# A change to a kernel

A Trainium2 kernel in raw Bass. Each change is traced through the code before it is run; then its result is given, and at the end why.

## The inputs

The reference program's inputs, by name, type and shape:

~~~text
x: float32 [12500, 64]
src: int32 [400000]
dst: int32 [400000]
edge_attr_64: float32 [400000, 64]
edge_weight1: float32 [400000, 1]
L0_gnn_Wl: float32 [64, 64]
L0_gnn_bl: float32 [64]
L0_gnn_Wn: float32 [64, 64]
L0_gnn_bn: float32 [64]
L1_gnn_W1: float32 [64, 64]
L1_gnn_as1: float32 [4, 16]
L1_gnn_ad1: float32 [4, 16]
L1_gnn_ae1: float32 [4, 16]
L1_gnn_We1: float32 [64, 1]
L1_gnn_b1: float32 [64]
L1_gnn_W2: float32 [64, 64]
L1_gnn_as2: float32 [4, 16]
L1_gnn_ad2: float32 [4, 16]
L1_gnn_ae2: float32 [4, 16]
L1_gnn_We2: float32 [64, 1]
L1_gnn_b2: float32 [64]
L1_gnn_gamma: float32 [64]
L1_gnn_beta: float32 [64]
~~~

## The kernel

This version passes the check below. Parts that the changes do not touch are left out, as marked.

~~~python
import concourse.bass as bass
from concourse import mybir
from contextlib import ExitStack
P = 128
N = 12500
E = 400000
D = 64
H, C = 4, 16
CHUNK = E // P
G = 25
GROUPS = CHUNK // G
NP, NJ = 128, 98
FULL = 112
TAIL = N - (NP - 1) * NJ
RUN = 7
RUNS = NJ // RUN
ROUND = 12582912.0
PAIRS = GROUPS // 2
QUADS = GROUPS // 4
AHEAD = 4
PICKS = 3
# ... lines 22 to 28 stand in the diff
ROW = ACC + H
PROJ = ROW + H
# ... lines 31 to 34 left out
PARTS = len(IN_PARTS)
HALF = PAIRS // 2
LO = 128
# ... lines 38 to 44 left out
I32 = mybir.dt.int32
# ... lines 46 to 49 left out
AX = mybir.AxisListType
def along(ap, axis, count):
    shape = list(ap.shape)
    return ap.unsqueeze(axis).broadcast_to(shape[:axis] + [count] + shape[axis:])
def slices(sizes):
    ends = [sum(sizes[:c + 1]) for c in range(len(sizes))]
    return [slice(end - size, end) for end, size in zip(ends, sizes)]
# ... lines 57 to 62 stand in the diff
    return [c for c, J in enumerate(IN) if J.start <= j < J.stop][0]
# ... lines 64 to 73 left out
def node_rows(table, J):
    v = table[0:(NP - 1) * NJ].rearrange("(p j) c -> p j c", p=NP - 1)
    whole = [(slice(lo, hi), v[lo:hi, J, :]) for lo, hi in ((0, FULL), (FULL, NP - 1))]
    stop = min(J.stop, TAIL)
    if J.start >= stop:
        return [(p, J, rows) for p, rows in whole]
    base = (NP - 1) * NJ
    rest = table[base + J.start:base + stop, :].rearrange("(p j) c -> p j c", p=1)
    return [(p, J, rows) for p, rows in whole] + [(slice(NP - 1, NP), slice(J.start, stop), rest)]
class Memory:
    def __init__(self, nc, ctx, ins):
        def sb(name, shape, dt=F32):
            return ctx.enter_context(nc.sbuf_tensor(name, shape, dt))
        def dram(name, shape, dt=F32):
            return nc.dram_tensor(name, shape, dt).ap()
        self.ins = ins
        self.node_in = [ctx.enter_context(nc.semaphore(f"node_in{c}")) for c in range(PARTS)]
# ... lines 91 to 96 stand in the diff
        self.dst = dram("dst_ordered", (E,), I32)
        self.edge_w = dram("edge_w_ordered", (E,))
        self.edge_attr = dram("edge_attr_ordered", (D, CHUNK, P))
        self.relu_table = dram("relu_table", (NP * NJ, D))
# ... lines 101 to 106 left out
        self.ident = sb("ident", [P, P])
        self.ones = sb("ones", [P, P])
        self.head_mask = sb("head_mask", [D, H])
        self.before = sb("before", [P, P])
        self.unordered = sb("unordered", [1, 1], I32)
        self.w_edge = sb("w_edge", [D + 1, D])
# ... lines 113 to 115 left out
        self.place = [sb(f"place{i}", [D, PROJ]) for i in range(2)]
# ... lines 117 to 119 left out
        self.rows = sb("rows", [NP, 5, D])
# ... lines 121 to 124 left out
        self.through = sb("through", [ACC, P])
# ... lines 126 to 134 left out
        self.run_ids = sb("run_ids", [NP, RUNS], I32)
        self.node_ids = sb("node_ids", [NP, NJ], I32)
        self.stat = sb("stat", [P, 4, NJ])
        self.cols = sb("cols", [P, 8, D])
        self.chunk_tmp = sb("chunk_tmp", [P, 6, P])
# ... lines 140 to 146 stand in the diff
        self.aself = sb("aself", [NP, NJ, H])
# ... lines 148 to 150 left out
        self.row_idx = sb("row_idx", [1, P], I32)
        self.psum = ctx.enter_context(nc.psum_tensor("psum", [P, 4096], F32))
    def pieces(self, J):
        if J.stop <= CUT:
            v, J = self.h_nodes[:, :, :].rearrange("p j c -> p (j c)").bitcast(BF16), J
        else:
# ... lines 157 to 162 stand in the diff
        at = (NJ - CUT) * PIECES * ACC
        return [v.rearrange("p (b e) -> p b e", e=P) for v in (self.dst_hi[:, 0:n], self.dst_lo[:, 0:n], spare[:, at:at + n])][0:PICKS]
    def area(self, at, *shape, parts=P, dt=F32, of=None):
        size = 1
        for s in shape:
            size *= s
        v = (self.work if of is None else of)[0:parts, at:at + size]
        if dt is not F32:
            v = v.bitcast(dt)
        names = "abcd"[:len(shape)]
        if len(shape) > 1:
            v = v.rearrange("p (" + " ".join(names) + ") -> p " + " ".join(names),
                            **{n: s for n, s in zip(names, shape)})
        return v
# ... lines 177 to 183 left out
def run_halves(eng, first, between, second):
    for start, end, body in ((0, QHALF, first), (QHALF, QUADS, second)):
        with eng.Fori(start, end) as i:
            for q in range(AHEAD):
                body(q, 4 * i + q, i)
        if start == 0:
            between()
    second(0, 4 * QUADS, QUADS, last=True)
def alone(q):
    return q == 0
def tiles_of(q, last, whole):
    return whole if last or not alone(q) else whole - 1
def tiles_before(q, i, last, whole):
    return i * tiles_of(q, False, whole) + tiles_of(q, last, whole)
# ... lines 198 to 204 stand in the diff
            m.row_idx[0:1, start:start + LOADS], engines=[mybir.EngineType.SP], min_val=0, max_val=N - 1,
            skip_runtime_bounds_check_because="they are numbers of nodes")
        for e, node in enumerate(nodes):
            sp.dma_start(rows[start + e:start + e + 1, column, :], table[bass.ds(node, 1), :]).then_inc(done, 16)
def layer_norm(nc, dve, x, y, sq, stat, cols, std_wanted, std_ready, nth):
# ... lines 210 to 221 left out
    dve.wait_ge(std_ready, nth)
# ... lines 223 to 229 left out
def setup(nc, m, ctx):
    ins = m.ins
    sems = []
    def sem(name):
        sems.append(nc.alloc_semaphore(name=f"setup_{name}"))
        return sems[-1]
    weights_in = sem("weights_in")
    x_in = [sem(f"x_in{c}") for c in range(PARTS)]
# ... lines 238 to 353 left out
    ins = m.ins
# ... lines 355 to 362 left out
    dst, src = (m.area(k * CHUNK, CHUNK, dt=I32) for k in range(2))
    weight, rank = (m.area(k * CHUNK, CHUNK) for k in (2, 3))
    at = 4 * CHUNK
    lanes, same, later = (m.area(at + k * P, P) for k in range(3))
# ... lines 367 to 369 left out
    index, place = (m.area(at + k, 1, dt=U32) for k in range(2))
    dst_col, cursor, total, after, new = (m.area(at + 2 + k, 1) for k in range(5))
# ... lines 372 to 374 left out
    attr = m.area(at, P, parts=D)
# ... lines 376 to 379 left out
    ps_rows = m.psum[:, 1024:1024 + D]
# ... lines 381 to 526 left out
def message_edges(nc, m, ctx, unordered):
    ins = m.ins
    def sem(name):
        return ctx.enter_context(nc.semaphore(f"l0_{name}"))
    attr_in = [sem(f"attr_in{k}") for k in range(2)]
    gathered = m.gathered
    rows_in = sem("rows_in")
    projected = sem("projected")
    relued = sem("relued")
# ... lines 536 to 543 left out
    picks_in = sem("picks_in")
# ... lines 545 to 549 left out
    hot = sem("hot")
    counted = sem("counted")
    counts_closed = sem("counts_closed")
    totals_ready = sem("totals_ready")
    before_ready = sem("before_ready")
# ... lines 555 to 560 stand in the diff
    rows_g = [m.area(q * G * D, G, D) for q in range(AHEAD)]
    at = AHEAD * G * D
# ... lines 563 to 566 left out
    ew_all = m.area(at + CHUNK, CHUNK)
    at += 2 * D * W
# ... lines 569 to 582 stand in the diff
    dst_v = m.dst.rearrange("(p f) -> p f", p=P)
    row_v = m.src.rearrange("(p f) -> f p", p=P)
# ... lines 585 to 590 left out
    last = m.chunk_tmp[0:ACC, 2, :]
# ... lines 592 to 629 stand in the diff
                    more_rows(q, 0)
# ... lines 631 to 650 left out
        def _(pool):
            nc.gpsimd.iota(m.chunk_tmp[:, 5, :].bitcast(I32), pattern=[[1, LO]], base=0, channel_multiplier=0)
            nc.gpsimd.iota(m.run_ids[:, :], pattern=[[1, RUNS]], base=0, channel_multiplier=RUNS)
# ... lines 654 to 662 stand in the diff
                pool.wait_ge(counts_out, 32)
# ... lines 664 to 671 left out
        def _(pe):
# ... lines 673 to 678 left out
            nc.tensor.matmul(ps_w, m.ones[:, :], wsum, start=True, stop=True).then_inc(products_ready, 1)
# ... lines 680 to 703 stand in the diff
                    done = nc.tensor.matmul(ps_count, hi_hot[:, slot, t, :], lo_hot[:, slot, t, :],
                                            start=False, stop=close and t == G - 1)
# ... lines 706 to 718 stand in the diff
            def body(q, g, i, last=False):
                k = q % 2
# ... lines 721 to 728 stand in the diff
                act.wait_ge(stored[k], 16 * (2 * i + q // 2 + 1))
                nc.scalar.activation(rows_out[k], sums[k][:, :, 1:W].rearrange("p c g -> p g c"), ACT.Copy).then_inc(rows_ready, 1)
                act.wait_ge(rows_ready, g + 1)
                act.dma_start(out_v[:, bass.ds(g * G, G), :], rows_out[k]).then_inc(stored[k], 16)
            def between():
                act.wait_ge(counts_ready, 1)
                act.dma_start(m.counts[1:HI * LO + 1, :].rearrange("(p j) o -> p (j o)", p=HI), run_count).then_inc(counts_out, 16)
                act.dma_start(m.counts[0:1, :], zeros[0:1, 0:1]).then_inc(counts_out, 16)
                act.wait_ge(counts_out, 32)
                act.dma_start(count, m.counts[1:NP * NJ + 1, :].rearrange("(p j) o -> p (j o)", p=NP)).then_inc(ranges_in, 16)
                act.dma_start(start, m.counts[0:NP * NJ, :].rearrange("(p j) o -> p (j o)", p=NP)).then_inc(ranges_in, 16)
            act.wait_ge(zeros_ready, 1)
            act.dma_start(m.adst_edges[0:E].rearrange("(p k f) h -> p k (f h)", p=P, k=25),
# ... lines 742 to 748 stand in the diff
            act.wait_ge(stored[1], 16 * (PAIRS + 1))
        @blk.vector
        def _(dve):
# ... lines 752 to 758 left out
            dve.drain()
# ... lines 760 to 765 stand in the diff
            nc.vector.memset(m.keep[:, 0:1], 0.0)
# ... lines 767 to 783 left out
                                        m.heads[i][:, 3:4].broadcast_to([D, P]), ALU.mult)
            dve.drain()
            dve.sem_inc(parts_ready, 1)
            dve.wait_ge(lanes_ready, 1)
            nc.vector.tensor_copy(lanes, m.chunk_tmp[:, 5, :].bitcast(I32))
            nc.vector.tensor_single_scalar(ew_all.bitcast(I32), dst_all, LO.bit_length() - 1, ALU.logical_shift_right)
            dve.drain()
            nc.vector.tensor_copy(m.dst_hi[:, :], ew_all.bitcast(I32))
            dve.drain()
# ... lines 793 to 798 stand in the diff
                nc.vector.tensor_copy(m.c_edge[i][:, :], ps_c[:, i, :])
# ... lines 800 to 804 left out
            nc.vector.tensor_tensor(m.cont[:, 1:P], ps_ends[:, 0, 1:P], last[:, 0:P - 1], ALU.is_equal)
            nc.vector.tensor_tensor(m.through[:, :], ps_ends[:, 0, :], last, ALU.is_equal)
            dve.drain()
# ... lines 808 to 820 stand in the diff
                nc.vector.tensor_copy(terms[:, :, 0:1], sums[k][:, :, G:W]).then_inc(terms_free, 1)
            def make_hot(slot, group, nth):
                dve.wait_ge(counted, nth)
                nc.vector.tensor_tensor(hi_hot[:, slot], along(m.dst_hi[:, bass.ds(group * G, G)], 2, HI),
# ... lines 825 to 857 stand in the diff
                nc.vector.tensor_tensor(found, m.node_ids[:, :], start, ALU.subtract)
# ... lines 859 to 870 left out
                dve.drain()
# ... lines 872 to 878 stand in the diff
            dve.drain()
# ... lines 880 to 888 left out
class Projection:
    def __init__(self, nc, m, sem):
        at = 2 * NJ * ROW
# ... lines 892 to 907 left out
    def tensor(self, pe, rows, J, weight, cols):
        before = self.flips["pe"]
# ... lines 910 to 919 left out
        def multiply(b):
            pe.wait_ge(self.flipped_out, before + b + 1)
            lo, hi = batches[b]
            for j in range(lo, hi):
                last = self.nc.tensor.matmul(product[:, j // each, j % each, :], self.flipped[b % 2][:, j - lo, :], weight,
# ... lines 925 to 935 left out
        before = self.flips["act"]
        batches = self.batches(J)
        self.flips["act"] += len(batches)
        for b, (lo, hi) in enumerate(batches):
# ... lines 940 to 945 left out
class AttentionTable:
    def __init__(self, nc, m, sem, layer, projection, parts):
        self.nc, self.m, self.layer, self.projection, self.parts = nc, m, layer, projection, parts
        self.table = m.area(NJ * ROW, NJ, ROW, parts=NP)
# ... lines 950 to 952 left out
        self.first_in = sem("table_first_in")
# ... lines 954 to 963 stand in the diff
    def split_scalar(self, act):
        nc, m = self.nc, self.m
        act.wait_ge(self.part_ready, len(self.parts))
        if self.layer == 0:
# ... lines 968 to 990 stand in the diff
        product = self.projection.product(PROJ, J)
        table, aside, aself = self.table[:, J, :], m.aside[:, J, :], m.aself[:, J, :]
        nc.vector.tensor_copy(by_bank(table, J), product[:, :, :, 0:ROW])
        nc.vector.tensor_copy(by_bank(aside, J), product[:, :, :, ROW:PROJ]).then_inc(self.projection.product_taken, 1)
# ... lines 995 to 1007 left out
        for c, J in enumerate(self.parts):
# ... lines 1009 to 1015 left out
    def sync(self, sp):
        m = self.m
        for c, J in enumerate(self.parts):
            sp.wait_ge(self.part_ready, c + 1)
            sp.dma_start(m.att_table.rearrange("(p j) c -> p j c", p=NP)[:, J, :], self.table[:, J, :]).then_inc(self.out, 16)
        sp.dma_start(m.adst_table.rearrange("(p j) c -> p j c", p=NP), m.aside[:, :, :]).then_inc(self.out, 16)
        if self.layer == 0:
            sp.dma_start(m.h_aside, m.h_nodes[:, :, :].rearrange("p j c -> p (j c)")).then_inc(self.kept, 16)
        sp.wait_ge(self.starts_out, 16 * NJ)
        sp.wait_ge(self.first_in, 16)
        sp.dma_start(m.adst_edges[0:E].rearrange("(p f) h -> p f h", p=P)[:, 0, :], self.first).then_inc(self.first_out, 16)
        sp.wait_ge(self.out, 16 * (len(self.parts) + 1))
        sp.wait_ge(self.first_out, 16)
def message_nodes(nc, m, ctx):
    def sem(name):
        return ctx.enter_context(nc.semaphore(f"nodes_{name}"))
# ... lines 1032 to 1036 left out
    carry_ready = sem("carry_ready")
# ... lines 1038 to 1045 stand in the diff
    sq = m.area(0, NJ, D, parts=NP, of=m.stream)
# ... lines 1047 to 1050 left out
    with nc.Block() as blk:
# ... lines 1052 to 1062 left out
        def _(pe):
            pe.wait_ge(tail_ready, 1)
            nc.tensor.transpose(ps_tail, tail[:, 0:D], m.ident[:, :]).then_inc(tail_flipped, 1)
            pe.wait_ge(carry_ready, 1)
            nc.tensor.transpose(ps_carry, carry_t[0:D, :], m.ident[0:D, 0:D]).then_inc(carry_flipped, 1)
# ... lines 1068 to 1071 left out
        def _(act):
            for c, J in enumerate(IN):
                projection.scalar(act, J, ACT.Copy)
                standard_deviation(nc, act, m.stat, J, std_wanted, std_ready, c + 1)
                projection.scalar(act, J, ACT.Copy)
# ... lines 1077 to 1082 stand in the diff
            nc.vector.tensor_copy(tail[:, 0:D], last_sums[:, :, G]).then_inc(tail_ready, 1)
# ... lines 1084 to 1091 left out
            dve.sem_inc(carry_ready, 1)
# ... lines 1093 to 1102 stand in the diff
                x4 = by_bank(x, J)
# ... lines 1104 to 1109 left out
def attention_edges(nc, m, ctx, layer):
    ins = m.ins
    def sem(name):
        return ctx.enter_context(nc.semaphore(f"edges{layer}_{name}"))
    inputs_in = [sem(f"inputs_in{k}") for k in range(2)]
    gathered = m.gathered
    rows_in = sem("rows_in")
# ... lines 1117 to 1120 left out
    exps_ready = sem("exps_ready")
# ... lines 1122 to 1131 stand in the diff
        nonlocal at
# ... lines 1133 to 1139 left out
    rows_g = [take(G, ROW)] + [m.area(q * G * ROW, G, ROW, of=m.stream) for q in range(AHEAD - 1)]
# ... lines 1141 to 1152 left out
    chosen = take(RUN, ACC)
    terms = m.psum[:, 0:ACC * W].rearrange("p (c g) -> p c g", c=ACC)
    weights = m.psum[:, 1792:1792 + H * W].rearrange("p (h g) -> p h g", h=H)
    lane = m.chunk_tmp[:, 0:PICKS, :]
    hots = m.run_hots()
    ps_lane = m.psum[:, 2048:2048 + PICKS * P].rearrange("p (c e) -> p c e", c=PICKS)
    ps_rows = [m.psum[:, 2560 + c * 512:2560 + c * 512 + RUN * ACC].rearrange("p (r c) -> p r c", r=RUN) for c in range(PICKS)]
    src_v = m.src.bitcast(U32).rearrange("(p f) -> p f", p=P)
    row_v = m.src.rearrange("(p f) -> f p", p=P)
# ... lines 1162 to 1166 left out
    with nc.Block() as blk:
# ... lines 1168 to 1211 left out
        def _(pool):
            def body(q, g, i, last=False):
                pool.wait_ge(m.idx_in[q], 16 * (i + 1) + idx_loads(q, layer + 1))
                pool.wait_ge(used[q % 2], 2 * i + q // 2 + 1)
                pool.sem_inc(m.turn, 1)
                for t in range(tiles_of(q, last, FEW)):
                    pool.indirect_dma_start(rows_g[q][:, t, :], None, m.att_table,
                                            bass.IndirectOffsetOnAxis(m.idx[:, q, t:t + 1], 0)).then_inc(gathered[q], 16)
            run_quads(pool, body)
# ... lines 1221 to 1238 stand in the diff
                    spread_lane(g + 1)
# ... lines 1240 to 1247 left out
        def _(act):
            def lay_out(k, g, n):
# ... lines 1250 to 1253 left out
                nc.scalar.activation(adst_s[:, :, 1:W], adst_in[k].rearrange("p g h -> p h g"), ACT.Copy).then_inc(laid_out, 1)
            def body(q, g, i, last=False):
# ... lines 1256 to 1259 left out
                nc.scalar.activation(by_head(factors), along(args[:, 0, :, :], 2, HC), ACT.Exp).then_inc(exps_ready, 1)
# ... lines 1261 to 1265 left out
                nc.scalar.activation(rows_out[k][:, :, 0:ACC], sums[k][:, :, 1:W].rearrange("p c g -> p g c"),
                                     ACT.Copy).then_inc(rows_ready, 1)
                act.wait_ge(rows_ready, g + 1)
                act.dma_start(out_v[:, bass.ds(g * G, G), :], rows_out[k]).then_inc(stored[k], 16)
# ... lines 1270 to 1275 left out
        def _(dve):
# ... lines 1277 to 1287 left out
            dve.sem_inc(carries_ready, 1)
# ... lines 1289 to 1301 stand in the diff
                nc.vector.tensor_reduce(rows_g[q][:, FEW + c, 0:ACC], chosen.rearrange("p r c -> p c r"), AX.X, ALU.add)
                dve.drain()
            def body(q, g, i, ahead=2):
# ... lines 1305 to 1322 left out
                last = ahead == 0
                dve.wait_ge(gathered[q], 16 * (tiles_before(q, i, last, FEW) + tiles_earlier(q, layer)))
# ... lines 1325 to 1359 left out
    def sem(name):
        return ctx.enter_context(nc.semaphore(f"nodes{layer}_{name}"))
# ... lines 1362 to 1379 left out
    h_in = sem("h_in")
    projection = None if final else Projection(nc, m, sem)
    table = None if final else AttentionTable(nc, m, sem, layer + 1, projection, OUT)
# ... lines 1383 to 1396 left out
    def heads(v, width=HC):
# ... lines 1398 to 1579 left out
    ctx = ExitStack()
# ... lines 1581 to 1589 left out
        for layer in range(2):
# ... lines 1591 to 1602 left out
    place = _np.zeros((D, ACC), _np.float32)
# ... lines 1604 to 1608 left out
    ins = {}
    for name, a in arrays.items():
        ins[name] = nc.dram_tensor(f"in_{name}", a.shape, _mybir.dt.from_np(a.dtype), kind="ExternalInput").ap()
# ... lines 1612 to 1615 left out
~~~

## The check

Each version is built for the chip and then run in the instruction-level simulator with its race detector on. The run must end, and the outputs must be finite and agree with the reference within bounds. A version can fail by a data race, a semaphore race, a deadlock, NaN or inf, wrong values, a read of memory that it has not written, or a refusal by the build. The simulator fills memory that was never written with NaN and refuses most reads of bytes that still belong to an earlier tile.

## Change 1, to the kernel above

~~~diff
--- before.py
+++ after.py
@@ -22,7 +22,11 @@
 FEW = G - PICKS
 ROWS = P // AHEAD
 LOADS = 32
-QHALF = QUADS // 2
+COUNTS = (2, 1, 2, 1)
+QHALF = (GROUPS - 1) // sum(COUNTS)
+PICKS_0 = 2
+FEW_0 = G - PICKS_0
+CUT_0 = 63
 PIECES = 3
 HC = C + 1
 ACC = H * HC
@@ -57,6 +61,7 @@
 IN, OUT = slices(IN_PARTS), slices(OUT_PARTS)
 CUT = 56
 PIECE_PARTS = slices((28, 28, 28, 14))
+RELU_PARTS = slices((7, 14, 14, 14, 14, 7, 14, 14))[::-1]
 def width(J):
     return J.stop - J.start
 def part_of(j):
@@ -91,6 +96,10 @@
         self.idx_in = [ctx.enter_context(nc.semaphore(f"idx_in{q}")) for q in range(AHEAD)]
         self.row_idx_in = ctx.enter_context(nc.semaphore("row_idx_in"))
         self.gathered = [ctx.enter_context(nc.semaphore(f"gathered{q}")) for q in range(AHEAD)]
+        self.lane_ready, self.spread, self.hot_ready, self.picked = (
+            ctx.enter_context(nc.semaphore(name)) for name in ("lane_ready", "spread", "hot_ready", "picked"))
+        self.first_piece, self.first_rest, self.second_piece, self.split = (
+            ctx.enter_context(nc.semaphore(name)) for name in ("first_piece", "first_rest", "second_piece", "split"))
         self.turn = ctx.enter_context(nc.semaphore("turn"))
         self.blank = sb("blank", [2, ROW])
         self.src = dram("src_ordered", (E,), I32)
@@ -140,7 +149,7 @@
         self.x_nodes = sb("x_nodes", [NP, NJ, D])
         self.h_nodes = sb("h_nodes", [NP, NJ, D])
         self.run_of = sb("run_of", [NP, RUNS])
-        self.pick_run = sb("pick_run", [P, GROUPS, PICKS])
+        self.pick_run = sb("pick_run", [P, GROUPS + 2, PICKS])
         self.pick_mask = sb("pick_mask", [P, GROUPS, PICKS * RUN], U8)
         self.h_aside = dram("h_aside", (NP, NJ * D))
         self.aside = sb("aside", [NP, NJ, H])
@@ -157,6 +166,22 @@
             v, J = self.one_hot[:, :, :, :].rearrange("p s g c -> p (s g c)"), slice(J.start - CUT, J.stop - CUT)
         n = PIECES * ACC
         return v[:, J.start * n:J.stop * n].rearrange("p (j s c) -> p j s c", s=PIECES, c=ACC)
+    def relu_pieces(self, J):
+        n = PIECES * D
+        if J.stop <= CUT_0:
+            v = self.h_nodes[:, :, :].rearrange("p j c -> p (j c)").bitcast(BF16)
+        else:
+            v, J = self.x_nodes[:, :, :].rearrange("p j c -> p (j c)").bitcast(BF16), slice(J.start - CUT_0, J.stop - CUT_0)
+        return v[:, J.start * n:J.stop * n].rearrange("p (j s c) -> p j s c", s=PIECES, c=D)
+    def relu_picks(self):
+        v = self.x_nodes[:, :, :].rearrange("p j c -> p (j c)")
+        at = (NJ - CUT_0) * PIECES * D // 2
+        n = RUNS * P // 2
+        hots = [v[:, at + c * n:at + (c + 1) * n].bitcast(BF16).rearrange("p (b e) -> p b e", e=P) for c in range(PICKS_0)]
+        at += PICKS_0 * n
+        lane = v[:, at:at + PICKS_0 * P].rearrange("p (c e) -> p c e", e=P)
+        at += PICKS_0 * P
+        return hots, lane, v[:, at:at + RUN * D].rearrange("p (r c) -> p r c", c=D)
     def run_hots(self):
         n = RUNS * P
         spare = self.one_hot[:, :, :, :].rearrange("p s g c -> p (s g c)")
@@ -198,7 +223,7 @@
 def tiles_in(q, whole):
     return QUADS * tiles_of(q, False, whole) + (whole if q == 0 else 0)
 def tiles_earlier(q, layer):
-    return tiles_in(q, G) + layer * tiles_in(q, FEW)
+    return tiles_in(q, FEW_0) + layer * tiles_in(q, FEW)
 def fetch_rows(nc, m, sp, rows, column, table, lo, done):
     for start in range(lo, lo + ROWS, LOADS):
         _, nodes = nc.values_load_multi_w_load_instructions(
@@ -555,6 +580,10 @@
     counts_ready = sem("counts_ready")
     counts_out = sem("counts_out")
     ranges_in = sem("ranges_in")
+    combined = sem("combined")
+    ew_free = sem("ew_free")
+    rest_ready = sem("rest_ready")
+    taken = sem("taken")
     fix_in = sem("fix_in")
     W = G + 1
     attr = [m.area(k * G * P, G, P, parts=D + 1, of=m.stream) for k in range(2)]
@@ -569,14 +598,18 @@
     rows_out = [m.area(at + k * G * D, G, D) for k in range(2)]
     at += 2 * G * D
     zeros = m.area(at, 500)
-    pick_src = m.area(at + 500, GROUPS, PICKS, dt=I32)
-    pick_place = m.area(at + 500 + GROUPS * PICKS, GROUPS, PICKS)
-    SPLIT = ((0, 13), (13, G))
-    proj = m.psum[:, 0:13 * D]
+    pick_place = m.area(at + 500, GROUPS, PICKS)
+    src_all = ew_all.bitcast(I32)
+    SPLIT = ((0, 7), (7, 13), (13, 19), (19, G))
+    SPLITS = len(SPLIT)
+    proj = m.psum[:, 0:7 * D]
+    ps_rows = m.psum[:, 512:512 + RUN * D].rearrange("p (r c) -> p r c", r=RUN)
     terms = m.psum[:, 1024:1024 + D * W].rearrange("p (c g) -> p c g", c=D)
-    BANK = 8
-    READY = 8
-    lanes = m.psum[:, 3072:3072 + LO]
+    ps_lane = m.psum[:, 3072:3072 + PICKS_0 * P].rearrange("p (c e) -> p c e", c=PICKS_0)
+    rests = [m.psum[:, at_rest:at_rest + 14 * D].rearrange("p (j c) -> p j c", c=D) for at_rest in (1024, 2048)]
+    hots, lane, chosen = m.relu_picks()
+    READY = AHEAD * SPLITS
+    lanes = m.psum[:, 3840:3840 + LO]
     ps_count = m.psum[0:HI, 3584:3584 + LO]
     ps_before = m.psum[0:HI, 3584 + LO:3584 + LO + 1]
     src_v = m.src.bitcast(U32).rearrange("(p f) -> p f", p=P)
@@ -592,38 +625,40 @@
     run_count = m.chunk_tmp[0:HI, 3, :]
     row_ones = m.chunk_tmp[0:HI, 4, :]
     count, start, found, empty = (m.stat[0:NP, i, :] for i in range(4))
-    ps_ends = m.psum[0:ACC, 1024:1024 + 2 * P].rearrange("p (a b) -> p a b", a=2)
-    ps_ext = m.psum[0:D, 1536:1536 + 2 * PROJ].rearrange("p (a b) -> p a b", a=2)
-    ps_c = m.psum[:, 2048:2048 + 2 * H].rearrange("p (a b) -> p a b", a=2)
-    ps_w = m.psum[:, 2048 + 2 * H:2048 + 2 * H + 1]
+    ps_ends = m.psum[0:ACC, 3072:3072 + 2 * P].rearrange("p (a b) -> p a b", a=2)
+    ps_ext = m.psum[0:D, 3328:3328 + 2 * PROJ].rearrange("p (a b) -> p a b", a=2)
+    ps_c = m.psum[:, 3488:3488 + 2 * H].rearrange("p (a b) -> p a b", a=2)
+    ps_w = m.psum[:, 3496:3497]
     with nc.Block() as blk:
         @blk.sync
         def _(sp):
             def load_idx(q, g):
                 sp.dma_start(m.idx[:, q, :], src_v[:, bass.ds(g * G, G)]).then_inc(m.idx_in[q], 16)
             def load_row_idx(g):
-                sp.dma_start(m.row_idx[:, :], row_v[bass.ds(g * G + G - 1, 1), :], allow_slow_non_contiguous=True).then_inc(m.row_idx_in, 16)
+                sp.dma_start(m.row_idx[:, :], row_v[bass.ds(g * G + FEW_0 - 1, 1), :], allow_slow_non_contiguous=True).then_inc(m.row_idx_in, 16)
             for q in range(AHEAD):
                 load_idx(q, q)
             load_row_idx(0)
             sp.dma_start(dst_all, dst_v).then_inc(dst_in, 16)
             sp.dma_start(ew_all, m.edge_w.rearrange("(p f) -> p f", p=P)).then_inc(ew_in, 16)
+            sp.wait_ge(ew_free, 1)
+            sp.dma_start(src_all, m.src.rearrange("(p f) -> p f", p=P)).then_inc(picks_in, 16)
             def stream(edge_attr):
                 def load_attr(k, g):
                     sp.dma_start(attr[k][0:D], edge_attr[:, bass.ds(g * G, G), :]).then_inc(attr_in[k], 16)
                 def more_idx(q, i):
-                    sp.wait_ge(gathered[q], 16 * tiles_before(q, i, False, G))
+                    sp.wait_ge(gathered[q], 16 * tiles_before(q, i, False, FEW_0))
                     sp.sem_inc(m.turn, 1)
                     load_idx(q, 4 * i + q + AHEAD)
                 def more_attr(q, i):
-                    sp.wait_ge(projected, READY + 2 * (4 * i + q + 1))
+                    sp.wait_ge(projected, READY + SPLITS * (4 * i + q + 1))
                     sp.sem_inc(m.turn, 1)
                     load_attr(q % 2, 4 * i + q + 2)
                 def more_rows(q, i):
                     if alone(q):
                         sp.wait_ge(m.row_idx_in, 16 * (i + 1))
                         sp.sem_inc(m.turn, 1)
-                    fetch_rows(nc, m, sp, rows_g[0], G - 1, m.relu_table, q * ROWS, rows_in)
+                    fetch_rows(nc, m, sp, rows_g[0], FEW_0 - 1, m.relu_table, q * ROWS, rows_in)
                 for k in range(2):
                     load_attr(k, k)
                 for q in range(AHEAD):
@@ -654,9 +689,9 @@
             nc.gpsimd.iota(m.node_ids[:, :], pattern=[[1, NJ]], base=E, channel_multiplier=NJ).then_inc(lanes_ready, 1)
             def body(q, g, i, last=False):
                 pool.wait_ge(m.idx_in[q], 16 * (i + 1))
-                pool.wait_ge(projected, 2 * (4 * i + q) + 2)
+                pool.wait_ge(projected, SPLITS * (4 * i + q + 1))
                 pool.sem_inc(m.turn, 1)
-                for t in range(tiles_of(q, last, G)):
+                for t in range(tiles_of(q, last, FEW_0)):
                     pool.indirect_dma_start(rows_g[q][:, t, :], None, m.relu_table,
                                             bass.IndirectOffsetOnAxis(m.idx[:, q, t:t + 1], 0)).then_inc(gathered[q], 16)
             def between():
@@ -680,24 +715,51 @@
             for slot in range(2):
                 zero = m.one_hot[:, slot, 0, :]
                 nc.tensor.matmul(ps_count, zero[:, 0:HI], zero[:, HI:HI + LO], start=(slot == 0), stop=False).then_inc(counted, 1)
+            def spread_lane(g):
+                pe.wait_ge(m.lane_ready, g + 1)
+                for c in range(PICKS_0):
+                    done = nc.tensor.matmul(ps_lane[:, c, :], lane[:, c, :], m.ident[:, :], start=True, stop=True)
+                done.then_inc(m.spread, 1)
+            def pick(g, c, first=0, end=RUNS):
+                if first == 0:
+                    pe.wait_ge(m.hot_ready, PICKS_0 * g + c + 1)
+                    pe.wait_ge(taken, PICKS_0 * g + c + 1)
+                for b in range(first, end):
+                    pieces = m.relu_pieces(slice(b * RUN, (b + 1) * RUN))
+                    for piece in range(PIECES):
+                        done = nc.tensor.matmul(ps_rows, hots[c][:, b, :], pieces[:, :, piece, :],
+                                                start=b == 0 and piece == 0, stop=b == RUNS - 1 and piece == PIECES - 1)
+                if end == RUNS:
+                    done.then_inc(m.picked, 1)
+            def project_part(q, g, i, part, last):
+                k = q % 2
+                lo, hi = SPLIT[part]
+                if part == 0:
+                    pe.wait_ge(attr_in[k], 16 * (2 * i + q // 2 + 1))
+                pe.wait_ge(relued, SPLITS * g + part + 1)
+                for t in range(lo, hi):
+                    nc.tensor.matmul(proj[:, (t - lo) * D:(t - lo + 1) * D], attr[k][:, t, :], m.w_edge[:, :],
+                                     start=t == lo, stop=False)
+                if part == 0:
+                    pe.wait_ge(gathered[q], 16 * tiles_before(q, i, last, FEW_0))
+                if part == SPLITS - 1:
+                    pe.wait_ge(combined, PICKS_0 * (g + 1))
+                    if alone(q) and not last:
+                        pe.wait_ge(rows_in, 16 * P * (i + 1))
+                nc.tensor.matmul(proj[:, 0:(hi - lo) * D], m.ident[:, :], rows_g[q][:, lo:hi, :].rearrange("p g c -> p (g c)"),
+                                 start=False, stop=True).then_inc(projected, 1)
             def project(q, g, i, last=False):
-                k = q % 2
-                pe.wait_ge(attr_in[k], 16 * (2 * i + q // 2 + 1))
-                for half, (lo, hi) in enumerate(SPLIT):
-                    pe.wait_ge(relued, 2 * g + half + 1)
-                    for t in range(lo, hi):
-                        nc.tensor.matmul(proj[:, (t - lo) * D:(t - lo + 1) * D], attr[k][:, t, :], m.w_edge[:, :],
-                                         start=(t - lo) % BANK == 0, stop=False)
-                    if half == 0:
-                        pe.wait_ge(gathered[q], 16 * tiles_before(q, i, last, G))
-                        if alone(q) and not last:
-                            pe.wait_ge(rows_in, 16 * P * (i + 1))
-                    for t in range(lo, hi, BANK):
-                        end = min(t + BANK, hi)
-                        last_one = nc.tensor.matmul(proj[:, (t - lo) * D:(end - lo) * D], m.ident[:, :],
-                                                    rows_g[q][:, t:end, :].rearrange("p g c -> p (g c)"),
-                                                    start=False, stop=True)
-                    last_one.then_inc(projected, 1)
+                project_part(q, g, i, 0, last)
+                if not last:
+                    pick(g + 1, 0, 0, RUNS // 2)
+                project_part(q, g, i, 1, last)
+                if not last:
+                    pick(g + 1, 0, RUNS // 2, RUNS)
+                project_part(q, g, i, 2, last)
+                if not last:
+                    spread_lane(g + 2)
+                    pick(g + 1, 1)
+                project_part(q, g, i, 3, last)
             def count_up(slot, nth, close=False):
                 pe.wait_ge(hot, nth)
                 for t in range(G):
@@ -706,13 +768,20 @@
                 done.then_inc(counts_closed if close else counted, 1)
             def first(q, g, i):
                 project(q, g, i)
-                for slot in range(2):
-                    count_up(slot, 2 * g + slot + 1)
+                pe.wait_ge(hot, sum(COUNTS) * i + sum(COUNTS[0:q + 1]))
+                for n in range(COUNTS[q]):
+                    nth = sum(COUNTS[0:q]) + n
+                    count_up(nth % 2, sum(COUNTS) * i + nth + 1)
             def between():
-                for nth in range(8 * QHALF + 1, GROUPS + 1):
+                for nth in range(sum(COUNTS) * QHALF + 1, GROUPS + 1):
                     count_up((nth - 1) % 2, nth, close=nth == GROUPS)
                 pe.wait_ge(totals_ready, 1)
                 nc.tensor.matmul(ps_before, m.before[0:HI, 0:HI], run_count[:, LO - 1:LO], start=True, stop=True).then_inc(before_ready, 1)
+            pe.wait_ge(m.split, len(RELU_PARTS))
+            spread_lane(0)
+            pick(0, 0)
+            spread_lane(1)
+            pick(0, 1)
             run_halves(pe, first, between, project)
         @blk.scalar
         def _(act):
@@ -721,8 +790,8 @@
                 act.wait_ge(scanned, g + 1)
                 nc.scalar.activation(keeps[:, :, 1:W], along(m.keep[:, bass.ds(g * G, G)], 1, D), ACT.Copy)
                 act.wait_ge(terms_free, g + 1)
-                for half, (lo, hi) in enumerate(SPLIT):
-                    act.wait_ge(projected, READY + 2 * g + half + 1)
+                for part, (lo, hi) in enumerate(SPLIT):
+                    act.wait_ge(projected, READY + SPLITS * g + part + 1)
                     nc.scalar.activation(terms[:, :, 1 + lo:1 + hi],
                                          proj[:, 0:(hi - lo) * D].rearrange("p (g c) -> p c g", c=D), ACT.Relu).then_inc(relued, 1)
                 act.wait_ge(scanned, g + 2)
@@ -742,7 +811,15 @@
                           along(zeros, 1, 25)).then_inc(adst_cleared, 16)
             act.dma_start(m.edge_sums[E:E + 2, :], m.blank[:, 0:D]).then_inc(adst_cleared, 16)
             act.dma_start(m.edge_rows[E:E + 2, :], m.blank[:, :]).then_inc(adst_cleared, 16)
-            act.dma_start(pick_src, m.src.rearrange("(p g t) -> p g t", p=P, t=G)[:, :, FEW:G]).then_inc(picks_in, 16)
+            for b, J in enumerate(RELU_PARTS):
+                rest = rests[b % 2][:, 0:width(J), :]
+                if b > 1:
+                    act.wait_ge(m.split, b - 1)
+                nc.scalar.activation(rest, m.h_nodes[:, J, :], ACT.Copy).then_inc(rest_ready, 1)
+                act.wait_ge(rest_ready, b + 1)
+                nc.scalar.activation(m.relu_pieces(J)[:, :, 0, :], rest, ACT.Copy).then_inc(m.first_piece, 1)
+                act.wait_ge(m.first_rest, b + 1)
+                nc.scalar.activation(m.relu_pieces(J)[:, :, 1, :], rest, ACT.Copy).then_inc(m.second_piece, 1)
             act.wait_ge(keep_ready, 1)
             run_halves(act, body, between, body)
             act.wait_ge(stored[0], 16 * (PAIRS + 2))
@@ -760,6 +837,7 @@
             dve.sem_inc(zeros_ready, 1)
             dve.sem_inc(projected, READY)
             dve.sem_inc(relued, 1)
+            dve.sem_inc(taken, 1)
             for k in range(2):
                 dve.sem_inc(stored[k], 16)
             dve.wait_ge(dst_in, 16)
@@ -793,6 +871,8 @@
             nc.vector.tensor_single_scalar(ew_all.bitcast(I32), dst_all, LO - 1, ALU.bitwise_and)
             dve.drain()
             nc.vector.tensor_copy(m.dst_lo[:, :], ew_all.bitcast(I32))
+            dve.drain()
+            dve.sem_inc(ew_free, 1)
             dve.wait_ge(products_ready, 1)
             for i in range(2):
                 nc.vector.tensor_copy(m.w_ext[i][:, :], ps_ext[:, i, :])
@@ -808,13 +888,62 @@
             nc.vector.tensor_tensor(m.through[:, :], m.through[:, :], m.cont[:, :], ALU.mult)
             nc.vector.memset(sums[1][:, :, G:W], 0.0)
             dve.drain()
+            for b, J in enumerate(RELU_PARTS):
+                rest = rests[b % 2][:, 0:width(J), :]
+                dve.wait_ge(m.first_piece, b + 1)
+                nc.vector.tensor_tensor(rest, rest, m.relu_pieces(J)[:, :, 0, :], ALU.subtract).then_inc(m.first_rest, 1)
+                dve.wait_ge(m.second_piece, b + 1)
+                nc.vector.tensor_tensor(m.relu_pieces(J)[:, :, 2, :], rest, m.relu_pieces(J)[:, :, 1, :], ALU.subtract).then_inc(m.split, 1)
+            dve.drain()
             nc.vector.tensor_copy(terms[:, :, 0:1], sums[1][:, :, G:W])
             dve.drain()
             dve.sem_inc(scanned, 1)
             dve.sem_inc(terms_free, 1)
+            dve.wait_ge(picks_in, 16)
+            run, place = m.pick_run[:, 0:GROUPS, :], pick_place
+            nc.vector.memset(m.pick_run[:, GROUPS:GROUPS + 2, :], 0.0)
+            nc.vector.tensor_copy(m.run_of[:, :], m.run_ids[:, :])
+            nc.vector.tensor_copy(place, src_all.rearrange("p (g t) -> p g t", t=G)[:, :, FEW:G])
+            dve.drain()
+            nc.vector.tensor_scalar(run, place, 1.0 / RUN, 0.5 / RUN - 0.5, ALU.mult, ALU.add)
+            dve.drain()
+            nc.vector.tensor_scalar(run, run, ROUND, None, ALU.add)
+            dve.drain()
+            nc.vector.tensor_scalar(run, run, -ROUND, None, ALU.add)
+            dve.drain()
+            nc.vector.scalar_tensor_tensor(place, run, -float(RUN), place, ALU.mult, ALU.add)
+            dve.drain()
+            nc.vector.tensor_tensor(m.pick_mask[:, :, :].rearrange("p g (c r) -> p (g c) r", r=RUN),
+                                    along(place.rearrange("p g c -> p (g c)"), 2, RUN),
+                                    along(lanes[:, 0:RUN], 1, GROUPS * PICKS), ALU.is_equal)
+            dve.drain()
+            def lane_of(g):
+                numbers = m.pick_run[:, bass.ds(g, 1), FEW_0 - FEW:PICKS].rearrange("p g c -> p (g c)")
+                nc.vector.tensor_copy(lane, along(numbers, 2, P)).then_inc(m.lane_ready, 1)
+            def make_pick_hot(g, c):
+                dve.wait_ge(m.spread, g + 1)
+                nc.vector.tensor_tensor(hots[c], along(ps_lane[:, c, :], 1, RUNS), along(m.run_of[:, :], 2, P),
+                                        ALU.is_equal).then_inc(m.hot_ready, 1)
+            def take_picked(q, g, c):
+                dve.wait_ge(m.picked, PICKS_0 * g + c + 1)
+                at = (FEW_0 - FEW + c) * RUN
+                mask = m.pick_mask[:, bass.ds(g, 1), at:at + RUN].rearrange("p g r -> p (g r)")
+                nc.vector.tensor_tensor(chosen, ps_rows, along(mask, 2, D), ALU.mult).then_inc(taken, 1)
+                dve.drain()
+                nc.vector.tensor_reduce(rows_g[q][:, FEW_0 + c, :], chosen.rearrange("p r c -> p c r"), AX.X,
+                                        ALU.add).then_inc(combined, 1)
+                dve.drain()
+            lane_of(0)
+            for c in range(PICKS_0):
+                make_pick_hot(0, c)
+            lane_of(1)
+            for c in range(PICKS_0):
+                take_picked(0, 0, c)
+                make_pick_hot(1, c)
+            lane_of(2)
             def scan(q, g, i, last=False):
                 k = q % 2
-                dve.wait_ge(relued, 2 * g + 3)
+                dve.wait_ge(relued, SPLITS * (g + 1) + 1)
                 nc.vector.tensor_tensor_scan(sums[k].rearrange("p c g -> p (c g)"), keeps.rearrange("p c g -> p (c g)"),
                                              terms.rearrange("p c g -> p (c g)"), 0.0, ALU.mult, ALU.add).then_inc(scanned, 1)
                 dve.drain()
@@ -825,33 +954,28 @@
                                         along(lanes[:, 0:HI], 1, G), ALU.is_equal)
                 nc.vector.tensor_tensor(lo_hot[:, slot], along(m.dst_lo[:, bass.ds(group * G, G)], 2, LO),
                                         along(lanes, 1, G), ALU.is_equal).then_inc(hot, 1)
+            def next_picks(q, g):
+                for c in range(PICKS_0):
+                    take_picked((q + 1) % AHEAD, g + 1, c)
+                    make_pick_hot(g + 2, c)
+                lane_of(g + 3)
             def first(q, g, i):
-                for slot in range(2):
-                    make_hot(slot, 2 * g + slot, 2 * g + slot + 1)
+                next_picks(q, g)
+                for n in range(COUNTS[q]):
+                    nth = sum(COUNTS[0:q]) + n
+                    make_hot(nth % 2, sum(COUNTS) * i + nth, sum(COUNTS) * i + sum(COUNTS[0:q]) + 2)
+                scan(q, g, i)
+            def second(q, g, i, last=False):
+                if not last:
+                    next_picks(q, g)
                 scan(q, g, i)
             def between():
-                for nth in range(8 * QHALF + 1, GROUPS + 1):
-                    make_hot((nth - 1) % 2, nth - 1, nth)
+                for nth in range(sum(COUNTS) * QHALF + 1, GROUPS + 1):
+                    make_hot((nth - 1) % 2, nth - 1, nth + 1)
                 dve.wait_ge(counts_closed, 1)
                 nc.vector.tensor_tensor_scan(run_count, row_ones, ps_count, 0.0, ALU.mult, ALU.add).then_inc(totals_ready, 1)
                 dve.wait_ge(before_ready, 1)
                 nc.vector.tensor_scalar(run_count, run_count, ps_before, None, ALU.add).then_inc(counts_ready, 1)
-                dve.wait_ge(picks_in, 16)
-                run, place = m.pick_run[:, :, :], pick_place
-                nc.vector.tensor_copy(m.run_of[:, :], m.run_ids[:, :])
-                nc.vector.tensor_copy(place, pick_src)
-                dve.drain()
-                nc.vector.tensor_scalar(run, place, 1.0 / RUN, 0.5 / RUN - 0.5, ALU.mult, ALU.add)
-                dve.drain()
-                nc.vector.tensor_scalar(run, run, ROUND, None, ALU.add)
-                dve.drain()
-                nc.vector.tensor_scalar(run, run, -ROUND, None, ALU.add)
-                dve.drain()
-                nc.vector.scalar_tensor_tensor(place, run, -float(RUN), place, ALU.mult, ALU.add)
-                dve.drain()
-                nc.vector.tensor_tensor(m.pick_mask[:, :, :].rearrange("p g (c r) -> p (g c) r", r=RUN),
-                                        along(place.rearrange("p g c -> p (g c)"), 2, RUN),
-                                        along(lanes[:, 0:RUN], 1, GROUPS * PICKS), ALU.is_equal)
                 dve.wait_ge(ranges_in, 32)
                 nc.vector.tensor_tensor(empty, count, start, ALU.is_equal)
                 dve.drain()
@@ -872,7 +996,7 @@
                 nc.vector.tensor_tensor(found, found, count, ALU.add)
                 dve.drain()
                 nc.vector.tensor_copy(m.last_row[:, :], found)
-            run_halves(dve, first, between, scan)
+            run_halves(dve, first, between, second)
             dve.wait_ge(fix_in, 16)
             nc.vector.tensor_scalar(fix[:, 1:2], fix[:, 0:1], m.chunk_end[:, :], None, ALU.is_gt)
             nc.vector.tensor_scalar(fix[:, 2:3], fix[:, 0:1], m.chunk_end[:, :], -1.0, ALU.min, ALU.add)
@@ -954,10 +1078,7 @@
         self.first_out = sem("table_first_out")
         self.first = m.cols[:, 7, 0:H]
         self.kept = sem("table_kept")
-        self.first_piece = sem("table_first_piece")
-        self.first_rest = sem("table_first_rest")
-        self.second_piece = sem("table_second_piece")
-        self.split = sem("table_split")
+        self.split_before = len(RELU_PARTS) + layer * len(PIECE_PARTS)
         self.rest = m.psum[0:NP, 1024:3072]
     def rest_of(self, J):
         return self.rest[:, 0:width(J) * ACC].rearrange("p (j c) -> p j c", c=ACC)
@@ -968,23 +1089,23 @@
             act.wait_ge(self.kept, 16)
         for b, J in enumerate(PIECE_PARTS):
             if b:
-                act.wait_ge(self.split, b)
+                act.wait_ge(m.split, self.split_before + b)
             rest = self.rest_of(J).rearrange("p j (h c) -> p j h c", h=H)
             table = self.table[:, J, 0:ACC].rearrange("p j (h c) -> p j h c", h=H)
             first = m.pieces(J)[:, :, 0, :].rearrange("p j (h c) -> p j h c", h=H)
             for to in (rest, first):
                 nc.scalar.activation(to[:, :, :, 0:C], table[:, :, :, 0:C], ACT.Copy)
             nc.scalar.activation(rest[:, :, :, C], self.table[:, J, ACC:ROW], ACT.Copy)
-            nc.scalar.activation(first[:, :, :, C], self.table[:, J, ACC:ROW], ACT.Copy).then_inc(self.first_piece, 1)
-            act.wait_ge(self.first_rest, b + 1)
-            nc.scalar.activation(m.pieces(J)[:, :, 1, :], self.rest_of(J), ACT.Copy).then_inc(self.second_piece, 1)
+            nc.scalar.activation(first[:, :, :, C], self.table[:, J, ACC:ROW], ACT.Copy).then_inc(m.first_piece, 1)
+            act.wait_ge(m.first_rest, self.split_before + b + 1)
+            nc.scalar.activation(m.pieces(J)[:, :, 1, :], self.rest_of(J), ACT.Copy).then_inc(m.second_piece, 1)
     def split_vector(self, dve):
         nc, m = self.nc, self.m
         for b, J in enumerate(PIECE_PARTS):
-            dve.wait_ge(self.first_piece, b + 1)
-            nc.vector.tensor_tensor(self.rest_of(J), self.rest_of(J), m.pieces(J)[:, :, 0, :], ALU.subtract).then_inc(self.first_rest, 1)
-            dve.wait_ge(self.second_piece, b + 1)
-            nc.vector.tensor_tensor(m.pieces(J)[:, :, 2, :], self.rest_of(J), m.pieces(J)[:, :, 1, :], ALU.subtract).then_inc(self.split, 1)
+            dve.wait_ge(m.first_piece, self.split_before + b + 1)
+            nc.vector.tensor_tensor(self.rest_of(J), self.rest_of(J), m.pieces(J)[:, :, 0, :], ALU.subtract).then_inc(m.first_rest, 1)
+            dve.wait_ge(m.second_piece, self.split_before + b + 1)
+            nc.vector.tensor_tensor(m.pieces(J)[:, :, 2, :], self.rest_of(J), m.pieces(J)[:, :, 1, :], ALU.subtract).then_inc(m.split, 1)
     def vector(self, dve, c):
         nc, m, J = self.nc, self.m, self.parts[c]
         self.projection.wait_product(dve, "dve")
@@ -1038,8 +1159,12 @@
     carry_flipped = sem("carry_flipped")
     std_wanted = sem("std_wanted")
     std_ready = sem("std_ready")
+    h_in = sem("h_in")
+    x_in = sem("x_in")
     projection = Projection(nc, m, sem)
     table = AttentionTable(nc, m, sem, 0, projection, IN)
+    spare = m.ins["x"][0:NJ - TAIL, :].rearrange("(p j) c -> p j c", p=1)
+    x_rows = node_rows(m.ins["x"], slice(0, NJ)) + [(slice(NP - 1, NP), slice(TAIL, NJ), spare)]
     W = G + 1
     last_sums = m.area(AHEAD * G * D + D * W, D, W)
     agg = m.area(0, NJ, D, parts=NP)
@@ -1077,6 +1202,9 @@
             table.split_scalar(act)
         @blk.sync
         def _(sp):
+            sp.dma_start(m.h_nodes[:, :, :], m.relu_table.rearrange("(p j) c -> p j c", p=NP)).then_inc(h_in, 16)
+            for p, cols, rows in x_rows:
+                sp.dma_start(m.x_nodes[p, cols, :], rows).then_inc(x_in, 16)
             table.sync(sp)
         @blk.vector
         def _(dve):
@@ -1093,10 +1221,13 @@
             dve.wait_ge(carry_flipped, 1)
             dve.wait_ge(fix_in, 16)
             nc.vector.tensor_tensor(fix, fix, ps_carry, ALU.add).then_inc(fix_ready, 1)
+            dve.wait_ge(x_in, 16 * len(x_rows))
             nc.vector.tensor_tensor(m.x_nodes[:, :, :], m.x_nodes[:, :, :], along(m.rows[:, 0, :], 1, NJ), ALU.add)
             dve.drain()
             for c, J in enumerate(IN):
                 x, h = m.x_nodes[:, J, :], m.h_nodes[:, J, :]
+                if c == 0:
+                    dve.wait_ge(h_in, 16)
                 dve.wait_ge(m.node_in[c], 16 * width(J))
                 nc.vector.tensor_tensor(agg[:, J, :], agg[:, J, :], h, ALU.add).then_inc(projection.rows_ready, 1)
                 projection.wait_product(dve, "dve")
@@ -1122,10 +1253,10 @@
     scanned = sem("scanned")
     rows_ready = sem("rows_ready")
     stored = [sem(f"stored{k}") for k in range(2)]
-    lane_ready = sem("lane_ready")
-    spread = sem("spread")
-    hot_ready = sem("hot_ready")
-    picked = sem("picked")
+    lanes_0 = GROUPS + 2 + layer * GROUPS
+    spreads_0 = GROUPS + 1 + layer * GROUPS
+    hots_0 = PICKS_0 * (GROUPS + 1) + layer * PICKS * GROUPS
+    picks_0 = PICKS_0 * GROUPS + layer * PICKS * GROUPS
     W = G + 1
     at = 0
     def take(*shape):
@@ -1221,18 +1352,18 @@
         @blk.tensor
         def _(pe):
             def spread_lane(g):
-                pe.wait_ge(lane_ready, g + 1)
+                pe.wait_ge(m.lane_ready, lanes_0 + g + 1)
                 for c in range(PICKS):
                     done = nc.tensor.matmul(ps_lane[:, c, :], lane[:, c, :], m.ident[:, :], start=True, stop=True)
-                done.then_inc(spread, 1)
+                done.then_inc(m.spread, 1)
             def pick(g, c):
-                pe.wait_ge(hot_ready, PICKS * g + c + 1)
+                pe.wait_ge(m.hot_ready, hots_0 + PICKS * g + c + 1)
                 for b in range(RUNS):
                     pieces = m.pieces(slice(b * RUN, (b + 1) * RUN))
                     for piece in range(PIECES):
                         done = nc.tensor.matmul(ps_rows[c], hots[c][:, b, :], pieces[:, :, piece, :],
                                                 start=b == 0 and piece == 0, stop=b == RUNS - 1 and piece == PIECES - 1)
-                done.then_inc(picked, 1)
+                done.then_inc(m.picked, 1)
             def body(g, more=True):
                 pick(g, 0)
                 if more:
@@ -1289,13 +1420,13 @@
             def flat(v):
                 return v.rearrange("p a g -> p (a g)")
             def lane_of(g):
-                nc.vector.tensor_copy(lane, along(m.pick_run[:, bass.ds(g, 1), :].rearrange("p g c -> p (g c)"), 2, P)).then_inc(lane_ready, 1)
+                nc.vector.tensor_copy(lane, along(m.pick_run[:, bass.ds(g, 1), :].rearrange("p g c -> p (g c)"), 2, P)).then_inc(m.lane_ready, 1)
             def make_hot(g, c):
-                dve.wait_ge(spread, g + 1)
+                dve.wait_ge(m.spread, spreads_0 + g + 1)
                 nc.vector.tensor_tensor(hots[c], along(ps_lane[:, c, :], 1, RUNS), along(m.run_of[:, :], 2, P),
-                                        ALU.is_equal).then_inc(hot_ready, 1)
+                                        ALU.is_equal).then_inc(m.hot_ready, 1)
             def take_picked(q, g, c):
-                dve.wait_ge(picked, PICKS * g + c + 1)
+                dve.wait_ge(m.picked, picks_0 + PICKS * g + c + 1)
                 mask = m.pick_mask[:, bass.ds(g, 1), c * RUN:(c + 1) * RUN].rearrange("p g r -> p (g r)")
                 nc.vector.tensor_tensor(chosen, ps_rows[c], along(mask, 2, ACC), ALU.mult)
                 dve.drain()
~~~

### Trace

1. Hunks in order.
- Constants: COUNTS, QHALF, PICKS_0 = 2, FEW_0 = 23, CUT_0 = 63, RELU_PARTS.
- Memory: eight shared semaphores, `pick_run` with two more groups, and views `relu_pieces` and `relu_picks` over `h_nodes` and `x_nodes`.
- `tiles_earlier` counts 23 tiles for the first layer.
- message_edges: new semaphores, four-part SPLIT, PSUM moves, src into `src_all`.
- SP, Pool: counts become FEW_0 and SPLITS.
- PE: `spread_lane`, `pick`, `project_part`, new `first` and `between`.
- ACT, DVE: splitting into bf16 pieces; picks, early masks, `next_picks`.
- AttentionTable and attention_edges: shared semaphores with bases.
- message_nodes: `h_nodes` and `x_nodes` are reloaded.

2. Loop limits. GROUPS = 125, QUADS = 31, and QHALF = 124 // 6 = 20. The first half makes 120 counts, and `between` does nth 121 to 125. Within a quad the slots are 0,1 / 0 / 1,0 / 1. The base 6i is even, so slots keep alternating, and nth 121 takes slot 0. No group of counts is missed or doubled.

3. PSUM, 512 floats a bank. `proj` has 448 columns in bank 0, and `ps_rows` has 448 in bank 1. `terms` is 1024 to 2688, banks 2 to 5. The two `rests` are 1024 to 1920 and 2048 to 2944, so each has its own bank pair. `ps_lane`, `ps_ends`, `ps_ext`, `ps_c` and `ps_w` lie in bank 6. `ps_count`, `ps_before` and `lanes` share bank 7. Each `proj` part now stays in one bank, so `start=t == lo` clears the bits once; the other slices overwrite and the identity matmul adds.

4. Can PE write `ps_count` while DVE reads `lanes` in bank 7? In `first`, DVE waits `counted` at 6i + sum(COUNTS[0:q]) + 2. With the two zero matmuls counted, that means every earlier count is over. PE waits `hot` at 6i + sum(COUNTS[0:q+1]) before any count of this body. For i = 0, q = 0 the values are counted 2 and hot 2; for q = 1 they are 4 and 3. In `between`, DVE waits nth + 1, again all earlier counts. The two engines alternate here.

5. The start of the same bank is less tight. After `dve.sem_inc(parts_ready, 1)` DVE writes `lanes`, while PE issues its products and then the zero matmuls to `ps_count`. No printed wait connects the write with those matmuls, nor the later mask read of `lanes`. The bytes are disjoint. The Trainium skill (PSUM) makes a collision two engines on one bank and quadrant at the same time. The 128-column copy follows `parts_ready` once the iotas are done, while PE still has at least the product matmuls to stream. The mask read follows eight splits and a DMA, by which time PE stands at `pe.wait_ge(m.split, len(RELU_PARTS))`. Overlap is improbable, but it is not excluded by a semaphore. Lines 673 to 678 are left out.

6. Splitting in place. The parts run 84:98, 70:84, 63:70, 49:63, 35:49, 21:35, 7:21, 0:7. A node is 256 bytes in fp32 and 384 in pieces. Part 49:63 writes bytes 18816 to 24192, which is old nodes 73.5 and up, already consumed. Part 21:35 writes 8064 to 13440, nodes 31.5 to 52.5; its own nodes are in `rest` by `act.wait_ge(rest_ready, b + 1)`. Part 0:7 ends at node 10.5. No unread source is lost. CUT_0 = 63 falls on a run border. In `x_nodes`, pieces end at float 3360, the hots at 5152, `lane` at 5408 and `chosen` at 5856, below 6272.

7. Split handshakes. ACT reuses a rest only at `split` b - 1, so b = 2 needs part 0 complete. DVE subtracts after `first_piece` and again after `second_piece`; ACT reads between on `first_rest`. When ACT goes on to b + 1, DVE's last subtraction uses the other bank pair. DVE drains before it writes `terms`.

8. Does the `src_all` DMA hit live bytes? It takes base+3125 to base+6250, once DVE drains and increments `ew_free`. The 2*D*W region ends at base+3328, then `rows_out` starts. `last_sums` is base+1664 to 3328, which overlaps by 203 floats. Is that `sums[1]`, which DVE clears without `picks_in`? The last group calls with q = 0, so k = 0, and message_nodes takes its tail from `last_sums`; hence that buffer is `sums[0]`. The definition of `sums[1]` is left out, so a shared allocation cannot be refuted, but nothing printed shows one. `sums[0]` is first written by the scan, on DVE after `place` was copied. ACT writes `rows_out` only after `scanned` reaches 2, also after that copy. The shown accesses are ordered.

9. Picks, start. PE: `spread_lane(0)`, then pick(0,0) on hot_ready 1 and taken 1 (preset), spread_lane(1) on lane_ready 2, pick(0,1) on hot_ready 2 and taken 2. DVE gives lane 0, hots 0, lane 1, then takes (0,0) at picked 1, which lets pick(0,1) run. make_hot(1,0) waits spread 2, which PE issued before pick(0,1). There is no cycle.

10. Body g = 0. pick(1,0) needs hot_ready 3 and taken 3, both given. Part 2 follows, then spread_lane(2) on lane_ready 3. DVE takes (1,0) at picked 3, makes hot (2,0) at spread 3, and releases pick(1,1). Part 3 waits combined 2, already there. A middle body, g = 60, repeats this with combined 122. At g = 123 DVE takes group 124, makes hots 125 and writes lane 126; `pick_run` has 127 groups and the last two are zeroed. PE spreads lane 125, the 126th. g = 124 runs no pick and waits combined 250, reached.

11. Reuse. `hots[c]` is rewritten after `picked`; `ps_rows` after `taken`; `lane` after `spread`; `ps_lane` after a lane increment which follows both hots on DVE, a strict FIFO. `take_picked` writes tiles 23 and 24 of the next buffer, whose previous group was projected before DVE's last scan. Pool writes tiles 0 to 22, or only 0 to 21 where SP's row goes to tile 22, inside part 3, which waits `rows_in`.

12. Counts. READY is 16; Pool for g = 4 waits 20, the end of group 0. `relued` starts at 1 and ends at 501, and the last scan waits 4*125 + 1 = 501. Bases for the next phase: lanes 127, spreads 126, hots 252, picks 250, split 8. Each equals the increments made above.

13. Reload. `x_rows` covers partitions 0:112, 112:127, 127 with 54 columns, and 127 with 44 spare columns; four DMAs and a wait of 64. `h_nodes` comes back from `relu_table` before the first `h` is used. That `h_nodes` held those same values depends on setup lines left out, and nothing printed contradicts it.

14. Masks. FEW_0 - FEW = 1, so `lane_of` takes picks 1 and 2, which are tiles 23 and 24, and the mask offset (1 + c)*7 matches. The two run-hots then select node p*98 + j.

15. Weighing: handshakes and counts close by number. The riskiest new access is the initial `lanes` write beside PE's zero matmuls in bank 7; the work queued before `ps_count` keeps them apart in time, and the loop is closed by `pe.wait_ge(hot, sum(COUNTS) * i + sum(COUNTS[0:q + 1]))`. The forecast is a pass, with a bank conflict at the start as the main alternative.

Verdict before the run: it passes the check (chance of passing: 64 in 100).

### Result

The version failed with a data race.

~~~text
PsumBankConflict: PSUM bank conflict (core 0): DVE WRITE(psum) and the earlier PE WRITE(psum) both use PSUM bank 7, partitions 0-31, and nothing orders them: the earlier instruction is PE instruction #10 and engine DVE is only synchronized with PE instructions through #1.
Prior Instruction I-6774 :  PE Matmult out=[dt.float32@psum_set+3584:[[4096, 98], [1, 128]]] in=[dt.bfloat16@one_hot_set+5748:[[11300, 128], [1, 128]], dt.bfloat16@one_hot_set+5650:[[11300, 128], [1, 98]]] start_tensor_calc=False stop_tensor_calc=False tile_size=(128, 128) tile_position=(0, 0)  update:S[l0_counted]++1
Current Instruction I-8915 : DVE TensorCopy wait:S[l0_lanes_ready]>=1 out=[dt.float32@psum_set+3840:[[4096, 128], [1, 128]]] in=[dt.int32@chunk_tmp_set+640:[[768, 128], [1, 128]]] 
  Fil
~~~

## Trying a fix

Step 5 of the trace found this fault. Its `lanes` copy is the DVE write at 3840, its zero matmul is PE instruction #10 at 3584; both lie in bank 7. DVE knows PE only through #1. A repair can put the copy behind both `counted` increments; the message is cut after that pair.

~~~diff
--- before.py
+++ after.py
@@ -864,4 +864,5 @@
             dve.sem_inc(parts_ready, 1)
             dve.wait_ge(lanes_ready, 1)
+            dve.wait_ge(counted, 2)
             nc.vector.tensor_copy(lanes, m.chunk_tmp[:, 5, :].bitcast(I32))
             nc.vector.tensor_single_scalar(ew_all.bitcast(I32), dst_all, LO.bit_length() - 1, ALU.logical_shift_right)
~~~

The two zero matmuls raise `counted` to 2, so the copy and the mask read follow them; PE's next bank 7 write waits for `hot`. DVE makes no increment between `parts_ready` and the `products_ready` wait that PE could need, and no wait stands between the products and zero matmuls, so no deadlock is expected. No count changes. A hidden second fault, such as `src_all` over left-out allocations or the reloads, is the main risk. Chance of passing: 72 in 100.

The patched version failed with a data race.

~~~text
RaceCondition: Single-core race (core 0)
WRITE(work) without proper synchronization with prior op WRITE(work) that updates l0_picks_in to 16, but this WRITE only waited on l0_picks_in >= 0 since its last clear or decrement (32 increments before that are not counted). The prior op is SDMA packets on HWDGE queue of SP (qSPDynamicHW) engines 0,1,2,3,4,5,6,7,8,9,10,11,12,13,14,15 (#33 on engine 0).
Prior Instruction I-620 :  SP DMACopy wait:S[l0_ew_free]>=1 out=[dt.int32@work_set+11189:[[16000, 128], [1, 3125]]] in=[dt.int32@src_ordered_set:[[3125, 128], [1, 3125]]] queue=qSPDynamicHW mode=Copy oob_is_err=True cce_op=AluOpType.bypass single_packet=False ant_dge_precooked=True  update:S[l0_picks_in]+=16
Current Instruction I-8940 : DVE Memset out=[dt.float32@work_set+9753:[[16000, 128], [26, 64]]] mode=Const constant=0 
~~~

### A second try, on top of the first

The first fault is gone: DVE passes the `lanes` copy, and a fault that it hid now shows. The memset at 9753 with step 26 and count 64 is `sums[1][:, :, G:W]`, so it reaches 9753 + 63*26 = 11391. The SP DMA fills `src_all` from 11189, and column 56, at 11209, is the first inside. That DMA waits only for `ew_free`; DVE waits for `picks_in` later. The change's early load of src sets this off, and step 8 set the wrong buffer aside. A wait before the memset would order the two but zero node numbers that `place` still needs; a memset before the DMA would lose its zeros. Those zeros serve, in print, only the copy into `terms[:, :, 0:1]`. A repair has to supply them there without `sums[1]`, by clearing `terms` directly.

~~~diff
--- before.py
+++ after.py
@@ -888,5 +888,4 @@
             dve.drain()
             nc.vector.tensor_tensor(m.through[:, :], m.through[:, :], m.cont[:, :], ALU.mult)
-            nc.vector.memset(sums[1][:, :, G:W], 0.0)
             dve.drain()
             for b, J in enumerate(RELU_PARTS):
@@ -897,5 +896,5 @@
                 nc.vector.tensor_tensor(m.relu_pieces(J)[:, :, 2, :], rest, m.relu_pieces(J)[:, :, 1, :], ALU.subtract).then_inc(m.split, 1)
             dve.drain()
-            nc.vector.tensor_copy(terms[:, :, 0:1], sums[1][:, :, G:W])
+            nc.vector.memset(terms[:, :, 0:1], 0.0)
             dve.drain()
             dve.sem_inc(scanned, 1)
~~~

No printed access touches `sums[1]` before its first scan, which follows the `picks_in` wait and the copy to `place` on DVE. ACT's `rows_out` writes, in the same bytes, wait for `scanned` 2, after that copy too. The memset of `terms` is fp32, stands where the copy stood, and no count moves. The risk is another hidden fault, in left-out areas or in the reload of `h_nodes` and `x_nodes`. Chance of passing: 75 in 100.

The patched version passed the check.

The pass confirms both repairs together; the patched version was not run on a chip. The added wait orders the `lanes` copy behind the zero matmuls, which may not overlap it in one bank and partition range; all that the change set out to do stays. "A repair has to supply them there without `sums[1]`" is too strong: clearing `sums[1]` after the copy to `place`, with the `terms` copy and both signals moved behind, would also do. The second try's "No printed access touches `sums[1]`" before its first scan holds by name only: in bytes, `ew_all` and `src_all` both cover its last 203 floats. DVE's drains and its waits for `ew_in` and `picks_in` keep those accesses ahead of the scan. The bytes that `rows_out` shares are those of `src_all`; it starts at 11392, where `sums[1]` ends.

## Why change 1 failed

For the first fault the rule is the check's: accesses of two engines to one PSUM bank and partition range need an order, even at disjoint columns. Before the change `lanes` stood in bank 6 and `ps_count` in bank 7, so the missing wait did no harm. The Trainium skill's PSUM page agrees on disjoint columns: if the accesses overlap in time on a chip, the run ends with status 1004 and the DVE write is mostly dropped.

The second fault is one of lifetime. Bytes that a DMA fills must not be written between its start and its last reader. Before the change picks came into `pick_src`, apart from `ew_all`. The load of `edge_w` into `ew_all` did cover the end of `sums[1]`, but DVE had already reused `ew_all` as scratch when it cleared `sums[1]`, so no load was in flight there. The early load made that buffer's first use clash with the wait for `picks_in` still ahead.

The trace in hindsight. Step 5 reached the very pair and wrote that "No printed wait connects the write with those matmuls". It then dismissed it as "Overlap is improbable", from a guessed timing of product matmuls against one copy. The check asks for an order, and no duration supplies one. Step 5 also put PE at the wrong wait during the mask read: the eight splits are done by then, so `pe.wait_ge(m.split, len(RELU_PARTS))` no longer holds PE. What keeps PE from going further is the wait for `m.lane_ready` in `spread_lane(0)`, since DVE calls `lane_of(0)` after that read. Step 15 repeated the error by saying the queued work "keeps them apart in time". Steps 3 and 4 were sound on the placing in bank 7 and on the loop.

Step 8 found an overlap of 203 floats but gave it to `last_sums`, because it used one base for two. `last_sums` starts at 6400 + 1664 = 8064 and ends at 9728. `src_all` starts at 11189, which is 8064 + 3125, so the region of 2*D*W floats starts at 8064 too and its second buffer ends at 11392. The 203 floats belong to that second buffer, `sums[1]`. The printed `at += 2*D*W` after `ew_all` hinted at two buffers from `at`; the DVE memset before `dve.wait_ge(picks_in, 16)` was printed, and step 8 named it. A buffer whose definition is left out had to stay a risk; "The shown accesses are ordered" closed it too early.

Step 8 also did not follow `keeps`, which ACT writes once `scanned` reaches 1, before the `picks_in` wait. The patched version keeps that order and passed, so that worry is not borne out. Likely `keeps` fills the 1664 floats between 6400 and 8064.

To carry over. When a PSUM tensor is moved into a bank that another engine uses, find for each of its accesses, the first write included, the semaphore waits, on either engine, that order it against every access of that engine to the same bank and partition range; a signal given before the write does not hold the other engine's accesses off it, and estimated durations do not count. When a load is moved earlier, compute its range from the true base, check that every earlier use of those bytes is ordered before its start, and check every other write up to its last reader.
